# A change to a kernel

A Trainium2 kernel in raw Bass. Each change is traced through the code before it is run; then its result is given, and at the end why.

## The kernel

This version passes the check below. Parts that the changes do not touch are left out, as marked.

~~~python
from contextlib import ExitStack
import concourse.bass as bass
from concourse import mybir
F32 = mybir.dt.float32
F32R = mybir.dt.float32r
BF16 = mybir.dt.bfloat16
ALU = mybir.AluOpType
ACT = mybir.ActivationFunctionType
AX = mybir.AxisListType
P = 128
NB = 4
L = 1024
D = 512
TT = L // P
HALF = TT // 2
KT = D // P
HB = 512
# ... lines 18 to 33 left out
NEG = -1.0e30
# ... lines 35 to 39 left out
NH, NS, HD = 32, 64, 16
PAIRS = NH // 2
# ... lines 42 to 44 left out
TAPS = 4
XZ_BANK = [0, 2, 4, 2, 0, 2, 4, 2]
# ... lines 47 to 52 stand in the diff
    def wait(self, eng, n, k):
        eng.wait_ge(self.sem, n * self.per + (k + 1))
class Chain:
    def __init__(self, eng, sem, per, n):
        self.eng, self.sem, self.per, self.n, self.k = eng, sem, per, n, 0
    def done(self, ins):
        self.k += 1
        ins.then_inc(self.sem, 1)
    def wait(self):
        self.eng.wait_ge(self.sem, self.n * self.per + self.k)
    def link(self, ins):
        self.done(ins)
        self.wait()
    def end(self):
        assert self.k == self.per, (self.sem, self.k, self.per)
def bc(ap, axis, n):
    a = ap.unsqueeze(axis)
    s = list(a.shape)
    s[axis] = n
    return a.broadcast_to(s)
def hybrid_layer(nc, x, Wqkv, bqkv, Wo, bo, W_in, conv_w, conv_b, z_bias, Dskip, W_out,
                 Wr, br, Wd, bd, Wu, bu, out):
    with ExitStack() as ctx:
        def sb(name, shape, dt=F32, at=ctx):
            return at.enter_context(nc.sbuf_tensor(name, shape, dt))
        def sem(name):
            return ctx.enter_context(nc.semaphore(name))
        def signal(name, per):
# ... lines 81 to 86 stand in the diff
        with ExitStack() as c2:
            wo = sb("wo", [P, KT, D], at=c2)
# ... lines 89 to 94 left out
        ident = sb("ident", [P, P])
# ... lines 96 to 98 left out
        tri = sb("tri", [P, P])
        after = sb("after", [P, P], F32R)
        onesr = sb("onesr", [P, P], F32R)
        ones = sb("ones", [P, P])
        before = sb("before", [P, E, E])
        halfs = sb("halfs", [P, TT])
        headof = sb("headof", [P, 2])
# ... lines 106 to 117 left out
        stats = sb("stats", [P, TT, 6])
        mv = sb("mv", [P, TT, 2])
# ... lines 120 to 125 stand in the diff
        s_load = sem("s_load")
        s_pre_act = sem("s_pre_act")
# ... lines 128 to 131 left out
        s_pre_st = sem("s_pre_st")
# ... lines 133 to 137 left out
        s_tick = sem("s_tick")
# ... lines 139 to 145 left out
        wv_lo = signal("wv_lo", 1)
# ... lines 147 to 151 left out
        ln_rstd = signal("ln_rstd", 2)
# ... lines 153 to 162 left out
        qkw_lo = signal("qkw_lo", 1)
# ... lines 164 to 166 left out
        vg_done = signal("vg_done", 1)
# ... lines 168 to 178 left out
        o_scaled = signal("o_scaled", 2)
# ... lines 180 to 189 left out
        al_dve = signal("al_dve", TT)
        sp_act = signal("sp_act", 3)
        a_dve = signal("a_dve", 1)
# ... lines 193 to 195 left out
        xzw_lo = signal("xzw_lo", 2 * KT)
        s_xz = [sem(f"s_xz{i}") for i in range(2)]
        xz_pe = signal("xz_pe", 8)
        xz_act = signal("xz_act", 8)
        xz_dve = signal("xz_dve", 8)
        xt_pe = signal("xt_pe", KT)
        xt_act = signal("xt_act", KT)
# ... lines 203 to 205 left out
        cp_pool = signal("cp_pool", 1)
# ... lines 207 to 222 stand in the diff
        dt_act = signal("dt_act", 1)
# ... lines 224 to 230 stand in the diff
        y_mid = signal("y_mid", 1)
        y_dve = signal("y_dve", 1)
        s_ysave = sem("s_ysave")
# ... lines 234 to 239 stand in the diff
        s_ze = sem("s_ze")
        s_zero = sem("s_zero")
# ... lines 242 to 253 stand in the diff
                eng.sem_inc(s.sem, 1)
        def barrier(eng, b):
            eng.sem_inc(s_tick, 1)
            eng.drain().then_inc(s_bar, 1)
            eng.wait_ge(s_bar, b * 5 + 10)
            eng.sem_inc(s_tick, 1)
        def first_barrier(eng):
            eng.drain().then_inc(s_bar, 1)
            eng.wait_ge(s_bar, 5)
            eng.sem_inc(s_tick, 1)
        with ExitStack() as c:
            tiles = sb("tiles", [P, 2, KT, KT * P], at=c)
            arow = sb("arow", [NH, D], at=c)
            afterf = sb("afterf", [P, P], at=c)
# ... lines 268 to 273 stand in the diff
            VG = sb("VG", [P, TT, P], at=c)
            OT = sb("OT", [P, GROUPS, L], at=c)
# ... lines 276 to 305 left out
        with ExitStack() as c:
            with ExitStack() as c2:
                xT = sb("xT", [P, KT, L], at=c2)
                zs = sb("zs", [P, KT, L], at=c2)
# ... lines 310 to 339 stand in the diff
        etmp2 = LM[:, 2:4, :].rearrange("p a c -> p (a c)")
# ... lines 341 to 351 left out
        def _(sp):
# ... lines 353 to 394 left out
            sp.wait_ge(s_pre_bul, 1)
# ... lines 396 to 402 stand in the diff
            with sp.Fori(0, NB) as b:
                for t in range(TT):
                    sp.wait_ge(s_out[t], b * 16 + 16)
                    sp.dma_start(X[:, t, :], x[bass.ds(b, 1), t * P:(t + 1) * P, :].rearrange("a p d -> p (a d)")).then_inc(s_x[t], 16)
                sp.wait_ge(s_bar, b * 5 + 5)
                sp.sem_inc(s_tick, 1)
# ... lines 409 to 432 left out
                    sp.dma_start(win_raw[:, t % 2, 0, 1].rearrange("p k n -> p (k n)"), in_dram[r]).then_inc(s_xz[t % 2], 16)
# ... lines 434 to 439 stand in the diff
                    xz_weights(t)
                for par in range(2):
                    pair_weights(par, par, 1)
                for t in range(2, 2 * KT + 2):
                    xz_pe.wait(sp, b, t - 1)
                    if t < 2 * KT:
# ... lines 446 to 451 stand in the diff
                        sp.sem_inc(s_tick, 1)
                    y_dve.wait(sp, b * PAIRS + j, 1)
                    for c4 in range(4):
                        sp.dma_start(yt[q * 32:(q + 1) * 32, :].rearrange("p (a c l) -> p a c l", a=2, c=4)[:, :, c4, :],
                                     y1[c4 * 32:(c4 + 1) * 32, :, :]).then_inc(s_ysave, 16)
                for last in (False, True):
                    with (sp.Fori(0, KT - 1) if not last else ExitStack()) as i:
                        m_ = KT - 1 if last else i
                        for q in range(4):
                            j = m_ * 4 + q
                            if not (last and q >= 2):
                                bc_pe.wait(sp, b * PAIRS + j, 2)
                                sp.sem_inc(s_tick, 1)
                                for w in range(2):
                                    pair_weights(j + 2, q % 2, w)
# ... lines 467 to 473 stand in the diff
                sp.sem_inc(s_tick, 1)
# ... lines 475 to 484 left out
        def _(pe):
# ... lines 486 to 569 left out
            with pe.Fori(0, NB) as b:
# ... lines 571 to 670 left out
                row_product(lambda dst, k, t0, first, end:
# ... lines 672 to 677 stand in the diff
                    for k in range(KT):
                        i = three(ps[:, 2 + t % 2, 0:WIN], uh[:, k, tok], ul[:, k, tok],
# ... lines 680 to 682 left out
                def decays():
                    a_dve.wait(pe, b, 1)
                    for at, lhs in ((0, after), (WIN, onesr)):
                        for part, src in enumerate((ah, al)):
# ... lines 687 to 698 stand in the diff
                    i.then_inc(xt_pe.sem, 1)
                for t in range(2 * KT):
                    xzw_lo.wait(pe, b, t + 1)
                    if t == 1:
                        al_dve.wait(pe, b, TT)
                    if t >= 3 and t != 2:
                        xz_dve.wait(pe, b, t - 1 if t % 2 else t - 3)
                    for c in range(2):
                        for k in range(KT):
                            i = three(ps[:, XZ_BANK[t] + c, :], win[:, t % 2, 0, 0, k, :], win[:, t % 2, 0, 1, k, :],
                                      uh[:, k, c * HB:(c + 1) * HB], ul[:, k, c * HB:(c + 1) * HB], k == 0, k == KT - 1)
# ... lines 710 to 715 stand in the diff
                    if w == 0 and c == 0:
                        bcw_lo.wait(pe, n, 1)
                    if c == 0 and not first:
                        bc_dve.wait(pe, n - 1, w + 1)
                    for k in range(KT):
                        i = three(ps[:, 2 * w + c, :], win[:, par, w, 0, k, :], win[:, par, w, 1, k, :],
                                  uh[:, k, c * HB:(c + 1) * HB], ul[:, k, c * HB:(c + 1) * HB],
# ... lines 723 to 801 stand in the diff
                        turn_x(KT - 1)
# ... lines 803 to 814 stand in the diff
                            b * 2 + 1, lambda: gate.wait(pe, b, KT - 1), lambda: gate.wait(pe, b, KT))
# ... lines 816 to 818 left out
        def _(act):
# ... lines 820 to 863 left out
            def pair_hi(n, par, occ):
                act.wait_ge(s_bc[par], occ * 32 + 32)
                act.copy(win[:, par, :, 0], win_raw[:, par, :, 1]).then_inc(bcw_hi.sem, 1)
            with act.Fori(0, NB) as b:
# ... lines 868 to 921 left out
                def wide(bank):
                    return ps[:, bank:bank + 2, :].rearrange("p a c -> p (a c)")
                def tokens_of_x(m):
                    xt_pe.wait(act, b, m + 1)
                    act.copy(Xtok[:, :, m * P:(m + 1) * P],
                             wide(6).rearrange("p (c n) -> p c n", c=NC)).then_inc(xt_act.sem, 1)
                for t in range(2 * KT):
# ... lines 929 to 933 left out
                    else:
                        if t >= 2:
                            xz_dve.wait(act, b, t - 1)
                        act.activation(etmp, wide(XZ_BANK[t]), ACT.Exp, scale=-1.0, bias=nzb[:, m:m + 1]).then_inc(s_ze, 1)
                        act.wait_ge(s_ze, b * KT + (m + 1))
                        act.activation(etmp, etmp, ACT.Identity, bias=1.0).then_inc(xz_act.sem, 1)
                    if t == 1:
# ... lines 941 to 946 stand in the diff
                        xz_hi(t + 2)
                    elif t % 2 == 0:
                        pair_hi(b * PAIRS, 0, b * 8)
                def tap(n, par, w):
                    if w == 0:
                        cp_pool.wait(act, n, 1)
                    bc_pe.wait(act, n, w + 1)
                    act.activation((Bt, Ct)[w][:, par, :], wide(2 * w), ACT.Identity, scale=cpt[:, par, w, TAPS - 1:TAPS],
                                   bias=cpt[:, par, w, TAPS:TAPS + 1]).then_inc(bc_act.sem, 1)
# ... lines 956 to 990 stand in the diff
                        tokens_of_x(KT - 1)
                for last in (False, True):
                    with (act.Fori(0, PAIRS // 2 - 1) if not last else ExitStack()) as i_:
                        j2 = PAIRS // 2 - 1 if last else i_
# ... lines 995 to 1002 left out
        def _(dve):
# ... lines 1004 to 1108 left out
            def wide(bank):
                return ps[:, bank:bank + 2, :].rearrange("p a c -> p (a c)")
            def pair_lo(n, par):
                bcw_hi.wait(dve, n, 1)
                dve.tensor_tensor(win[:, par, :, 1], win_raw[:, par, :, 1], win[:, par, :, 0].bitcast(F32),
                                  ALU.subtract).then_inc(bcw_lo.sem, 1)
            with dve.Fori(0, NB) as b:
# ... lines 1116 to 1184 left out
                dve.tensor_scalar(a_raw[:, :, :], a_raw[:, :, :], 0.0, -1.0, ALU.max, ALU.mult).then_inc(s_ma, 1)
                dve.wait_ge(s_ma, b * 3 + 1)
                dve.tensor_tensor(a_f[:, :, :], a_raw[:, :, :], a_abs[:, :, :], ALU.subtract).then_inc(s_ma, 1)
                dve.wait_ge(s_ma, b * 3 + 2)
# ... lines 1189 to 1194 stand in the diff
                                                     dst[:, k:L], ALU.mult, ALU.add)
# ... lines 1196 to 1238 stand in the diff
                    if ahead:
                        conv_pair(n + 1, 1 - par, 1)
                bcw_lo.wait(dve, b * PAIRS, 1)
# ... lines 1242 to 1244 left out
                def gate_tile(m, n):
                    dve.wait_ge(s_ysave, n * 64 + 128)
                    one = slice(m, m + 1) if isinstance(m, int) else bass.ds(m, 1)
# ... lines 1248 to 1258 left out
                    dve.tensor_tensor(tile(gl), zm, tile(gh).bitcast(F32), ALU.subtract).then_inc(gate.sem, 1)
                for last in (False, True):
                    with (dve.Fori(0, KT - 1) if not last else ExitStack()) as i_:
# ... lines 1262 to 1268 stand in the diff
                        gate_tile(m, b * PAIRS + m * 4 + 3)
# ... lines 1270 to 1273 left out
        def _(pool):
# ... lines 1275 to 1277 left out
            for dst, value in fills:
                a = dst[tuple(slice(None) for _ in dst.shape)]
# ... lines 1280 to 1285 stand in the diff
            def select(dst, pattern, cm, base, op, fill):
                return pool.affine_select(out=dst, in_=dst, compare_op=op, fill=fill, base=base,
                                          pattern=pattern, channel_multiplier=cm)
            select(ident[:, :], [[-1, P]], 1, 0, ALU.not_equal, 1.0).then_inc(s_const, 1)
# ... lines 1290 to 1293 left out
            select(afterf[:, :], [[-1, P]], 1, 0, ALU.is_gt, 0.0).then_inc(s_mask, 1)
            pool.wait_ge(s_mask, len(fills) + 1)
            pool.tensor_copy(after[:, :], afterf[:, :])
# ... lines 1297 to 1302 stand in the diff
                    pool.wait_ge(s_pre_ca, n * 2 + 5)
# ... lines 1304 to 1307 left out
            def until(sig, n, k):
                sig.wait(pool, n, k)
                pool.sem_inc(s_tick, 1)
            def inverse_roots(n):
                for h in range(2):
                    until(ln_var, n, h + 1)
                    hs = slice(h * HALF, (h + 1) * HALF)
# ... lines 1315 to 1320 left out
            with pool.Fori(0, NB) as b:
# ... lines 1322 to 1374 left out
                pool.sem_inc(s_tick, 1)
                def taps_of(n, j, par):
                    pool.tensor_copy(cpt[:, par, 0, :], conv[:, bass.ds(j + KT, 1), :].rearrange("p a k -> p (a k)"))
                    pool.tensor_copy(cpt[:, par, 1, :], conv[:, bass.ds(j + KT + PAIRS, 1), :].rearrange("p a k -> p (a k)")
# ... lines 1379 to 1410 stand in the diff
                        i = pool.tensor_scalar(SB_[:, 1:NC, h, :], Sc[:, h * HD:(h + 1) * HD, 0:NC - 1].rearrange("p q c -> p c q"),
                                               headof[:, h:h + 1], None, ALU.mult)
                    i.then_inc(st_pool.sem, 1)
                    keep(2)
                    keep(3)
                taps_of(b * PAIRS, 0, 0)
                until(xt_act, b, KT)
                for last in (False, True):
                    with (pool.Fori(0, PAIRS // 2 - 1) if not last else ExitStack()) as i_:
                        j2 = PAIRS // 2 - 1 if last else i_
# ... lines 1421 to 1448 left out
~~~

## The check

Each version is built for the chip and then run in the instruction-level simulator with its race detector on. The run must end, and the outputs must be finite and agree with the reference within bounds. A version can fail by a data race, a semaphore race, a deadlock, NaN or inf, wrong values, a read of memory that it has not written, or a refusal by the build. The simulator fills memory that was never written with NaN and refuses most reads of bytes that still belong to an earlier tile.

## Change 1, to the kernel above

~~~diff
--- before.py
+++ after.py
@@ -47,6 +47,9 @@
 NC = L // P
 EPS = 1e-5
 WIN = 256
+GRID = 3072.0
+CROWS = 4 + 4 * 2 * NC
+SEG_BANK = [6, 7, 7, 4]
 class Signal:
     def __init__(self, sem, per):
         self.sem, self.per = sem, per
@@ -81,6 +84,9 @@
             return Signal(sem(name), per)
         in_dram = nc.dram_tensor("in_t", (CONV_TILES + KT, P, KT * P), F32, kind="Internal").ap()
         wout_dram = nc.dram_tensor("wout_t", (P, KT * D), F32, kind="Internal").ap()
+        grid_dram = nc.dram_tensor("grid_t", (CROWS, 2 * L), F32, kind="Internal").ap()
+        cum_dram = nc.dram_tensor("cum_t", (PAIRS, 4, 2 * NC, P), F32, kind="Internal").ap()
+        ed_dram = nc.dram_tensor("ed_t", (NH, NC, P), F32, kind="Internal").ap()
         X = sb("X", [P, TT, D])
         uh = sb("uh", [P, KT, L], F32R)
         ul = sb("ul", [P, KT, L], F32R)
@@ -120,6 +126,7 @@
         veps = sb("veps", [P, TT])
         rstd = sb("rstd", [P, TT])
         xh = sb("xh", [P, 2, D])
+        sl = [sb(f"sl{i}", [CROWS, P], F32R) for i in range(2)]
         ps = ctx.enter_context(nc.psum_tensor("ps", [P, 8, HB], F32))
         s_const = sem("s_const")
         s_mask = sem("s_mask")
@@ -207,16 +214,22 @@
         bc_pe = signal("bc_pe", 2)
         bc_act = signal("bc_act", 2)
         bc_dve = signal("bc_dve", 2)
-        ar_pool = signal("ar_pool", 1)
-        cd_act = signal("cd_act", 1)
+        xd_pool = signal("xd_pool", 1)
+        cm_dve = signal("cm_dve", 1)
+        cm_pe = signal("cm_pe", 1)
+        cm_act = signal("cm_act", 1)
+        cm_low = signal("cm_low", 1)
+        ed_in = signal("ed_in", 1)
+        ed_act = signal("ed_act", 1)
+        s_cumw = sem("s_cumw")
+        s_grid = sem("s_grid")
+        s_cum = [sem(f"s_cum{i}") for i in range(2)]
+        s_ed = [sem(f"s_ed{i}") for i in range(2)]
         xp_pool = signal("xp_pool", 1)
-        seg_pool = signal("seg_pool", 4)
         sel_pool = signal("sel_pool", 4)
         st_pool = signal("st_pool", 1)
         bt_pe = signal("bt_pe", 2)
         bt_act = signal("bt_act", 2)
-        ed_pe = signal("ed_pe", 1)
-        ed_act = signal("ed_act", 1)
         ds_pe = signal("ds_pe", 1)
         ds_act = signal("ds_act", 1)
         dt_pe = signal("dt_pe", 1)
@@ -224,7 +237,7 @@
         scan = signal("scan", 1)
         seg_pe = signal("seg_pe", 4)
         seg_act = signal("seg_act", 4)
-        g_pe = signal("g_pe", 4)
+        g_pe = signal("g_pe", 2)
         m_dve = signal("m_dve", 4)
         yb_pe = signal("yb_pe", 1)
         ya_pe = signal("ya_pe", 1)
@@ -234,6 +247,8 @@
         s_ma = sem("s_ma")
         s_xzc = sem("s_xzc")
         s_bcc = [sem(f"s_bcc{w}") for w in range(2)]
+        s_grid_pool = sem("s_grid_pool")
+        s_grain = sem("s_grain")
         s_gate = sem("s_gate")
         s_kone = sem("s_kone")
         s_bias = sem("s_bias")
@@ -242,12 +257,12 @@
         gate = signal("gate", KT)
         SIGNALS_OF = {
             "vector": [wout_lo, bcw_lo, ln_var, ln_xh, ln_lo, v_done, w_add, pj_lo, a_max, o_copied, o_rec, z_dve, g_in, g_w, u_add,
-                       al_dve, a_dve, xz_dve, bc_dve, scan, m_dve, y_mid, y_dve, gate],
+                       al_dve, a_dve, cm_dve, cm_low, ed_in, xz_dve, bc_dve, scan, m_dve, y_mid, y_dve, gate],
             "scalar": [wout_hi, wv_hi, qkw_hi, xzw_hi, bcw_hi, ln_hi, pj_hi, m_act, ex, g_exp, t_act, sp_act, dc_act, xz_act, xt_act, bc_act,
-                       bt_act, ed_act, ds_act, dt_act, seg_act, cd_act],
-            "gpsimd": [wv_lo, qkw_lo, xzw_lo, ln_rstd, vg_done, o_scaled, cp_pool, ar_pool, xp_pool, seg_pool, sel_pool, st_pool],
+                       bt_act, cm_act, ed_act, ds_act, dt_act, seg_act],
+            "gpsimd": [wv_lo, qkw_lo, xzw_lo, ln_rstd, vg_done, o_scaled, cp_pool, xd_pool, xp_pool, sel_pool, st_pool],
             "tensor": [ln_tp, v_pe, w_pe, pj, a_pe, m_pe, st_pe, pv, z_pe, t_pe, u_pe, al_pe, dc_pe,
-                       xz_pe, xt_pe, bc_pe, bt_pe, ed_pe, ds_pe, dt_pe, seg_pe, g_pe, yb_pe, ya_pe],
+                       xz_pe, xt_pe, bc_pe, bt_pe, cm_pe, ds_pe, dt_pe, seg_pe, g_pe, yb_pe, ya_pe],
         }
         def start(eng, name):
             for s in SIGNALS_OF[name]:
@@ -268,6 +283,7 @@
             wdf = sb("wdf", [P, KT, ZC], at=c)
             buf = sb("buf", [3 * E, D], at=c)
             bul = sb("bul", [3 * E, D], F32R, at=c)
+            grid = sb("grid", [CROWS, 2 * L], at=c)
             rows = X[:, :, :].rearrange("p (a k) d -> p a k d", a=2)
         with ExitStack() as c:
             V = sb("V", [P, TT, D], at=c)
@@ -310,30 +326,37 @@
             gh = sb("gh", [P, KT, L], F32R, at=c)
             gl = sb("gl", [P, KT, L], F32R, at=c)
             Xtok = sb("Xtok", [P, NC, D], at=c)
-            Bt = sb("Bt", [P, 2, L], at=c)
-            Ct = sb("Ct", [P, 2, L], at=c)
-            CD = sb("CD", [P, NC, 2, P], at=c)
             with ExitStack() as c2:
                 a_raw = sb("a_raw", [P, NC, NH], at=c2)
                 a_abs = sb("a_abs", [P, NC, NH], at=c2)
+                a_f = sb("a_f", [P, NC, NH], at=c2)
+                ah = sb("ah", [P, NC, NH], F32R, at=c2)
+                al = sb("al", [P, NC, NH], F32R, at=c2)
+                a_up = sb("a_up", [P, NC, NH], at=c2)
+                a_1 = sb("a_1", [P, NC, 2, PAIRS], at=c2)
+                a_2 = sb("a_2", [P, NC, 2, PAIRS], at=c2)
+            with ExitStack() as c2:
+                sb("a_room", [P, L], at=c2)
+                sb("a_room2", [P, L], at=c2)
+                cums = sb("cums", [P, 4, 2 * P], F32R, at=c2)
+                cum2 = sb("cum2", [P, 2 * P], at=c2)
+                edx = sb("edx", [P, 2 * P], at=c2)
+                eds = sb("eds", [P, 2 * P], at=c2)
+            Bt = sb("Bt", [P, 2, L], at=c)
+            Ct = sb("Ct", [P, 2, L], at=c)
             BT = sb("BT", [P, NC, P], at=c)
             LM = sb("LM", [P, 4, HB], at=c)
-            segh = sb("segh", [P, 2, HB], F32R, at=c)
-            segl = sb("segl", [P, 2, HB], F32R, at=c)
+            sg = [sb(f"sg{i}", [CROWS, 2 * L], F32R, at=c) for i in range(2)]
             cpt = sb("cpt", [P, 2, 2, TAPS + 1], at=c)
             XP = sb("XP", [P, NC, 2, 2, HD], at=c)
             xd = sb("xd", [P, NC, 2, HD], at=c)
-            arep = sb("arep", [P, NC, 2, HD], at=c)
             E0 = sb("E0", [P, 2, HD, NC], at=c)
-            edec = sb("edec", [P, 2, P], at=c)
+            edec = sb("edec", [P, 2, 2, P], at=c)
             dS = sb("dS", [P, 2, P], at=c)
             dT = sb("dT", [P, 2 * HD, NC], at=c)
             Sc = dS[:, :, :].rearrange("p a t -> p (a t)").rearrange("p (q c) -> p q c", c=NC)
             SB_ = sb("SB", [P, NC, 2, HD], at=c)
             y1 = sb("y1", [P, 2, P], at=c)
-            a_f = sb("a_f", [P, NC, NH], at=c)
-            ah = sb("ah", [P, NC, NH], F32R, at=c)
-            al = sb("al", [P, NC, NH], F32R, at=c)
             dec = sb("dec", [P, NC, NH], at=c)
             etot = sb("etot", [P, NC, NH], at=c)
         etmp = LM[:, 0:2, :].rearrange("p a c -> p (a c)")
@@ -396,7 +419,9 @@
             sp.dma_start(bu3[2 * E:3 * E, :].bitcast(F32), bul[2 * E:3 * E, :].bitcast(F32)).then_inc(s_pre_st, 16)
             sp.wait_ge(s_pre_act, KT)
             sp.dma_start(wout_dram, wo[:, :, :].rearrange("p k n -> p (k n)")).then_inc(s_pre_st, 16)
-            sp.wait_ge(s_pre_st, 16 * 2)
+            sp.wait_ge(s_grid_pool, 5)
+            sp.dma_start(grid_dram, grid[:, :]).then_inc(s_pre_st, 16)
+            sp.wait_ge(s_pre_st, 16 * 3)
             first_barrier(sp)
             for t in range(TT):
                 sp.sem_inc(s_out[t], 16)
@@ -434,6 +459,35 @@
                 def pair_weights(j, par, w):
                     sp.dma_start(win_raw[:, par, w, 1].rearrange("p k n -> p (k n)"),
                                  in_dram[bass.ds(j + (KT + w * PAIRS), 1)].rearrange("a p f -> p (a f)")).then_inc(s_bc[par], 16)
+                def store_decays():
+                    cm_low.wait(sp, b, 1)
+                    for c4 in range(4):
+                        for h in range(2):
+                            rows_ = slice(c4 * NH + h * PAIRS, c4 * NH + (h + 1) * PAIRS)
+                            sp.dma_start(cum_dram.rearrange("j r (h e f) t -> j r h f e t", h=2, f=4)[:, :, h, c4],
+                                         cums[rows_, :, :].bitcast(F32).rearrange("p r (e t) -> p r e t", e=2)).then_inc(s_cumw, 16)
+                    ed_act.wait(sp, b, 1)
+                    for c4 in range(4):
+                        for h in range(2):
+                            rows_ = slice(c4 * NH + h * PAIRS, c4 * NH + (h + 1) * PAIRS)
+                            sp.dma_start(ed_dram.rearrange("(j h) (e f) t -> j h f e t", h=2, f=4)[:, h, c4],
+                                         eds[rows_, :].rearrange("p (e t) -> p e t", e=2)).then_inc(s_cumw, 16)
+                def pair_cums(j, par):
+                    one = bass.ds(j, 1)
+                    for g in range(2):
+                        at = g * (2 + 4 * NC)
+                        sp.dma_start(sg[par][at:at + 2, :].bitcast(F32),
+                                     cum_dram[one, 2 * g:2 * g + 2, :, :].rearrange("j r k t -> (j r) (k t)")).then_inc(s_cum[par], 16)
+                        sp.dma_start(sl[par][at + 2:at + 2 + 4 * NC, :].bitcast(F32),
+                                     cum_dram[one, 2 * g:2 * g + 2, :, :].rearrange("j r k t -> (j r k) t")).then_inc(s_cum[par], 16)
+                def pair_decay(j, par):
+                    two = bass.ds(j * 2, 2)
+                    for c4 in range(4):
+                        for h in range(2):
+                            at = c4 * 32 + h * HD
+                            src = ed_dram[bass.ds(j * 2 + h, 1), :, :].rearrange("h (e f) t -> h f e t", f=4)[:, c4]
+                            sp.dma_start(edec[at:at + HD, par, :, :],
+                                         src.rearrange("h e t -> (h e) t").partition_broadcast(HD)).then_inc(s_ed[par], 16)
                 for par in range(2):
                     sp.wait_ge(s_pre_out[par], 5 * 16)
                 for t in range(2):
@@ -446,6 +500,17 @@
                         xz_weights(t)
                     else:
                         pair_weights(t - 2 * KT, t % 2, 0)
+                    if t == 2:
+                        for par in range(2):
+                            sp.dma_start(sg[par][:, :].bitcast(F32), grid_dram).then_inc(s_grid, 16)
+                    if t == 4:
+                        store_decays()
+                    if t == 6:
+                        sp.wait_ge(s_cumw, b * 256 + 256)
+                        sp.wait_ge(s_grid, b * 32 + 32)
+                        pair_cums(0, 0)
+                        for par in range(2):
+                            pair_decay(par, par)
                 def save_y(j, q):
                     if q == 0:
                         gate.wait(sp, b, m_)
@@ -467,7 +532,11 @@
                             elif q == 2:
                                 bc_pe.wait(sp, b * PAIRS + j, 2)
                                 sp.dma_start(wout_raw, wout_dram.rearrange("p (k n) -> p k n", k=KT)).then_inc(s_wout, 16)
+                            if not (last and q == 3):
+                                pair_cums(j + 1, (q + 1) % 2)
                             save_y(j, q)
+                            if not (last and q >= 2):
+                                pair_decay(j + 2, q % 2)
                 sp.wait_ge(s_ysave, b * (PAIRS * 64) + (PAIRS * 64 + 64))
                 w_pe.wait(sp, b * 2 + 1, TT)
                 first_weights()
@@ -672,6 +741,8 @@
                             pe.matmul(dst, OT[:, k, t0:t0 + P], wo[:, k, :], start=first, stop=end),
                             b * 2, lambda: o_scaled.wait(pe, b * 8 + 5, 2), lambda: o_scaled.wait(pe, b * 8 + 7, 2))
                 experts(b * 4 + 1, b * 2)
+                def quarter(c):
+                    return slice((c % 4) * 32, (c % 4 + 1) * 32), slice((c // 4) * P, (c // 4 + 1) * P)
                 def decay_logits(t, tok):
                     if t >= 2:
                         al_dve.wait(pe, b, t - 1)
@@ -687,12 +758,21 @@
                             i = pe.matmul(ps[:, 6, at:at + NC * NH], lhs[:, :], src[:, :, :].rearrange("p c h -> p (c h)"),
                                           start=(part == 0), stop=(part == 1))
                     i.then_inc(dc_pe.sem, 1)
+                def sums():
+                    cm_dve.wait(pe, b, 1)
+                    for k, src in enumerate((a_1, a_2)):
+                        for c in range(NC):
+                            rows_, cols = quarter(c)
+                            i = pe.matmul(ps[rows_, 7, cols.start + k * 2 * P:cols.stop + k * 2 * P], src[:, c, :, :].rearrange("p h j -> p (h j)"), tri[:, :],
+                                          start=True, stop=True)
+                    i.then_inc(cm_pe.sem, 1)
                 def turn_x(t):
                     xz_dve.wait(pe, b, 2 * t + 2)
                     if t >= 1:
                         xt_act.wait(pe, b, t)
                     else:
                         dc_act.wait(pe, b, 1)
+                        ed_in.wait(pe, b, 1)
                     for c in range(NC):
                         i = pe.transpose(ps[:, 6 + c // 4, (c % 4) * P:(c % 4 + 1) * P],
                                          xT[:, t, c * P:(c + 1) * P], ident[:, :])
@@ -710,6 +790,7 @@
                     i.then_inc(xz_pe.sem, 1)
                     if t == 1:
                         decays()
+                        sums()
                     elif t >= 2 and t % 2 == 0:
                         turn_x(t // 2 - 1)
                 def project_half(n, occ, par, w, c, first=False):
@@ -723,79 +804,74 @@
                                   k == 0, k == KT - 1)
                     if c:
                         i.then_inc(bc_pe.sem, 1)
-                def quarter(c):
-                    return slice((c % 4) * 32, (c % 4 + 1) * 32), slice((c // 4) * P, (c // 4 + 1) * P)
-                def mix(n, par, ahead):
+                def mix(n, par, ahead, occ):
                     def project_ahead(w, c):
                         if ahead is not None:
                             project_half(n + 1, ahead, 1 - par, w, c)
                     def segment(q):
-                        seg_pool.wait(pe, n, q + 1)
-                        if q == 1:
-                            ed_act.wait(pe, n, 1)
-                        if q >= 2:
-                            seg_act.wait(pe, n, q - 1)
-                        for part, src in enumerate((segh, segl)):
-                            i = pe.matmul(ps[:, 4 + 3 * (q % 2), :], after[:, :],
-                                          src[:, q % 2, :], start=(part == 0), stop=(part == 1))
-                        i.then_inc(seg_pe.sem, 1)
-                    def inner(q):
                         if q == 0:
-                            cd_act.wait(pe, n, 1)
-                        if q == 1:
+                            pe.wait_ge(s_cum[par], occ * 64 + 64)
+                        elif q == 1:
+                            bt_act.wait(pe, n, 2)
+                        elif q == 2:
+                            seg_act.wait(pe, n, 2)
+                        else:
                             dt_act.wait(pe, n, 1)
-                        if q >= 2:
-                            m_dve.wait(pe, n, q - 1)
-                        for c in (2 * q, 2 * q + 1):
-                            i = pe.matmul(ps[:, 5 + q % 2, (c % 2) * WIN:(c % 2 + 1) * WIN], Bt[:, par, c * P:(c + 1) * P],
-                                          CD[:, c, :, :].rearrange("p h t -> p (h t)"), start=True, stop=True)
+                        at = (q % 2) * L + (q // 2) * HB
+                        pe.matmul(ps[:, SEG_BANK[q], :], sl[par][:, :], sg[par][:, at:at + HB],
+                                  start=True, stop=True).then_inc(seg_pe.sem, 1)
+                    def inner(half):
+                        if half == 0:
+                            bc_dve.wait(pe, n, 2)
+                            seg_act.wait(pe, n, 1)
+                        else:
+                            m_dve.wait(pe, n, 2)
+                        for k in range(4):
+                            tok = slice((half * 4 + k) * P, (half * 4 + k + 1) * P)
+                            for h in range(2):
+                                hs = slice(h * NS, (h + 1) * NS)
+                                i = pe.matmul(ps[:, 5 + h, k * P:(k + 1) * P], Bt[hs, par, tok], Ct[hs, par, tok],
+                                              start=True, stop=True)
                         i.then_inc(g_pe.sem, 1)
                     project_ahead(0, 0)
                     bc_dve.wait(pe, n, 1)
                     y_dve.wait(pe, n, 0)
                     for c in range(NC):
-                        i = pe.transpose(ps[:, 4 + c // 4, (c % 4) * P:(c % 4 + 1) * P], Bt[:, par, c * P:(c + 1) * P], ident[:, :])
+                        i = pe.transpose(ps[:, 4 + 3 * (c // 4), (c % 4) * P:(c % 4 + 1) * P], Bt[:, par, c * P:(c + 1) * P], ident[:, :])
                         if c % 4 == 3:
                             i.then_inc(bt_pe.sem, 1)
-                    ar_pool.wait(pe, n, 1)
+                    segment(0)
+                    project_ahead(0, 1)
+                    bt_act.wait(pe, n, 2)
+                    xd_pool.wait(pe, n, 1)
                     for c in range(NC):
                         rows_, cols = quarter(c)
-                        i = pe.matmul(ps[rows_, 7, cols], arep[:, c, :, :].rearrange("p h q -> p (h q)"), tri[:, :], start=True, stop=True)
-                    i.then_inc(ed_pe.sem, 1)
-                    project_ahead(0, 1)
-                    bt_act.wait(pe, n, 2)
-                    for c in range(NC):
-                        rows_, cols = quarter(c)
-                        i = pe.matmul(ps[rows_, 6, cols], xd[:, c, :, :].rearrange("p h q -> p (h q)"), BT[:, c, :], start=True, stop=True)
+                        i = pe.matmul(ps[rows_, 4, cols], xd[:, c, :, :].rearrange("p h q -> p (h q)"), BT[:, c, :], start=True, stop=True)
                     i.then_inc(ds_pe.sem, 1)
-                    segment(0)
                     inner(0)
                     segment(1)
-                    project_ahead(1, 0)
                     ds_act.wait(pe, n, 1)
                     for a in range(2):
-                        i = pe.transpose(ps[:, 6, a * P:(a + 1) * P], dS[:, a, :], ident[:, :])
+                        i = pe.transpose(ps[:, 4, (2 + a) * P:(3 + a) * P], dS[:, a, :], ident[:, :])
                     i.then_inc(dt_pe.sem, 1)
+                    project_ahead(1, 0)
                     segment(2)
+                    segment(3)
                     inner(1)
-                    segment(3)
-                    inner(2)
-                    inner(3)
                     project_ahead(1, 1)
-                    seg_act.wait(pe, n, 3)
+                    seg_act.wait(pe, n, 4)
                     st_pool.wait(pe, n, 1)
                     for c in range(NC):
                         rows_, cols = quarter(c)
                         i = pe.matmul(ps[rows_, 4, cols], SB_[:, c, :, :].rearrange("p h q -> p (h q)"), Ct[:, par, c * P:(c + 1) * P], start=True, stop=True)
                     i.then_inc(yb_pe.sem, 1)
-                    seg_act.wait(pe, n, 4)
                     m_dve.wait(pe, n, 4)
                     xp_pool.wait(pe, n, 1)
                     for c in range(NC):
                         rows_, cols = quarter(c)
                         for h in range(2):
                             i = pe.matmul(ps[rows_, 7, cols], XP[:, c, h, :, :].rearrange("p g q -> p (g q)"),
-                                          LM[:, c // 2, ((c % 2) * 2 + h) * P:((c % 2) * 2 + h + 1) * P], start=(h == 0), stop=(h == 1))
+                                          LM[:, (c // 4) * 2 + h, (c % 4) * P:(c % 4 + 1) * P], start=(h == 0), stop=(h == 1))
                     i.then_inc(ya_pe.sem, 1)
                 for w in range(2):
                     if w:
@@ -803,12 +879,13 @@
                         xz_dve.wait(pe, b, 2 * KT)
                     for c in range(2):
                         project_half(b * PAIRS, b * 8, 0, w, c, first=True)
+                xt_act.wait(pe, b, KT)
                 for last in (False, True):
                     with (pe.Fori(0, PAIRS // 2 - 1) if not last else ExitStack()) as i_:
                         j2 = PAIRS // 2 - 1 if last else i_
                         for par in range(2):
                             n = b * PAIRS + j2 * 2 + par
-                            mix(n, par, None if last and par else b * 8 + j2 + par)
+                            mix(n, par, None if last and par else b * 8 + j2 + par, b * 8 + j2)
                 wout_lo.wait(pe, b, 1)
                 row_product(lambda dst, k, t0, first, end:
                             three(dst, gh[:, k, t0:t0 + P], gl[:, k, t0:t0 + P], woh[:, k, :], wol[:, k, :], first, end),
@@ -941,6 +1018,14 @@
                         dc_pe.wait(act, b, 1)
                         act.activation(dec[:, :, :].rearrange("p c h -> p (c h)"), ps[:, 6, 0:NC * NH], ACT.Exp)
                         act.activation(etot[:, :, :].rearrange("p c h -> p (c h)"), ps[:, 6, WIN:WIN + NC * NH], ACT.Exp).then_inc(dc_act.sem, 1)
+                        cm_pe.wait(act, b, 1)
+                        act.copy(cums[:, 0, :], ps[:, 7, 0:2 * P])
+                        act.copy(cums[:, 2, :], ps[:, 7, 2 * P:4 * P])
+                        act.copy(cum2[:, :], ps[:, 7, 2 * P:4 * P]).then_inc(cm_act.sem, 1)
+                    elif t == 2:
+                        ed_in.wait(act, b, 1)
+                        act.activation(eds[:, :], edx[:, :], ACT.Exp).then_inc(ed_act.sem, 1)
+                        tokens_of_x(m - 1)
                     elif t >= 2 and t % 2 == 0:
                         tokens_of_x(m - 1)
                     if t + 2 < 2 * KT:
@@ -956,35 +1041,29 @@
                 def mix(n, par, ahead, later):
                     for a in range(2):
                         bt_pe.wait(act, n, a + 1)
-                        act.copy(BT[:, a * 4:(a + 1) * 4, :], ps[:, 4 + a, :].rearrange("p (c n) -> p c n", c=4)).then_inc(bt_act.sem, 1)
-                    ed_pe.wait(act, n, 1)
-                    act.activation(edec[:, :, :].rearrange("p a t -> p (a t)"), ps[:, 7, 0:2 * P], ACT.Exp).then_inc(ed_act.sem, 1)
-                    bc_dve.wait(act, n, 2)
-                    for h in range(2):
-                        i = act.activation(CD[:, :, h, :], Ct[:, par, :].rearrange("p (c t) -> p c t", t=P),
-                                           ACT.Copy, scale=headof[:, h:h + 1])
-                    i.then_inc(cd_act.sem, 1)
+                        act.copy(BT[:, a * 4:(a + 1) * 4, :], ps[:, 4 + 3 * a, :].rearrange("p (c n) -> p c n", c=4)).then_inc(bt_act.sem, 1)
+                    def segment(q):
+                        seg_pe.wait(act, n, q + 1)
+                        act.activation(LM[:, q, :], ps[:, SEG_BANK[q], :], ACT.Exp).then_inc(seg_act.sem, 1)
+                    segment(0)
+                    if later is not None:
+                        pair_hi(n + 2, par, later)
                     if ahead:
                         tap(n + 1, 1 - par, 0)
                     ds_pe.wait(act, n, 1)
-                    act.copy(dS[:, :, :].rearrange("p a t -> p (a t)"), ps[:, 6, 0:2 * P]).then_inc(ds_act.sem, 1)
-                    def segment(q):
-                        seg_pe.wait(act, n, q + 1)
-                        act.activation(LM[:, q, :], ps[:, 4 + 3 * (q % 2), :], ACT.Exp).then_inc(seg_act.sem, 1)
-                    segment(0)
+                    act.copy(dS[:, :, :].rearrange("p a t -> p (a t)"), ps[:, 4, 0:2 * P]).then_inc(ds_act.sem, 1)
                     segment(1)
                     dt_pe.wait(act, n, 1)
                     for a in range(2):
                         i = act.copy(dT[:, :, a * 4:(a + 1) * 4].rearrange("p q f -> p f q"),
-                                     ps[:, 6, a * P:(a + 1) * P].rearrange("p (f q) -> p f q", f=4))
+                                     ps[:, 4, (2 + a) * P:(3 + a) * P].rearrange("p (f q) -> p f q", f=4))
                     i.then_inc(dt_act.sem, 1)
-                    if later is not None:
-                        pair_hi(n + 2, par, later)
                     segment(2)
                     segment(3)
                     if ahead:
                         tap(n + 1, 1 - par, 1)
                 pair_hi(b * PAIRS + 1, 1, b * 8)
+                act.wait_ge(s_cumw, b * 256 + 256)
                 for w in range(2):
                     tap(b * PAIRS, 0, w)
                     if w == 0:
@@ -1189,6 +1268,13 @@
                 dve.tensor_copy(ah[:, :, :], a_f[:, :, :]).then_inc(s_ma, 1)
                 dve.wait_ge(s_ma, b * 3 + 3)
                 dve.tensor_tensor(al[:, :, :], a_f[:, :, :], ah[:, :, :].bitcast(F32), ALU.subtract).then_inc(a_dve.sem, 1)
+                def by_pair(a):
+                    return a[:, :, :].rearrange("p c (j h) -> p c h j", h=2)
+                dve.tensor_scalar(a_up[:, :, :], a_f[:, :, :], GRID, None, ALU.add).then_inc(s_grain, 1)
+                dve.wait_ge(s_grain, b * 2 + 1)
+                dve.tensor_scalar(a_1[:, :, :, :], by_pair(a_up), -GRID, None, ALU.add).then_inc(s_grain, 1)
+                dve.wait_ge(s_grain, b * 2 + 2)
+                dve.tensor_tensor(a_2[:, :, :, :], by_pair(a_f), a_1[:, :, :, :], ALU.subtract).then_inc(cm_dve.sem, 1)
                 def taps(dst, src, par_of, ticks, sig):
                     for k in range(1, TAPS):
                         i = dve.scalar_tensor_tensor(dst[:, k:L], src[:, 0:L - k], par_of(TAPS - 1 - k),
@@ -1196,43 +1282,62 @@
                         if k < TAPS - 1:
                             ticks.link(i)
                     i.then_inc(sig.sem, 1)
+                def low_sums():
+                    cm_act.wait(dve, b, 1)
+                    dve.tensor_tensor(cums[:, 1, :], ps[:, 7, 0:2 * P], cums[:, 0, :].bitcast(F32), ALU.subtract)
+                    dve.tensor_tensor(cums[:, 3, :], cum2[:, :], cums[:, 2, :].bitcast(F32), ALU.subtract).then_inc(cm_low.sem, 1)
+                    dve.tensor_tensor(edx[:, :], ps[:, 7, 0:2 * P], cum2[:, :], ALU.add).then_inc(ed_in.sem, 1)
                 ch = Chain(dve, s_xzc, 12, b)
                 for t in range(2 * KT):
                     m = t // 2
                     xz_act.wait(dve, b, t + 1)
                     if t % 2:
                         taps(xT[:, m, :], wide(XZ_BANK[t]), lambda k: conv[:, m, k:k + 1], ch, xz_dve)
+                        if t == 1:
+                            low_sums()
                     else:
                         ch.link(dve.reciprocal(etmp2, etmp))
                         dve.scalar_tensor_tensor(zs[:, m, :], wide(XZ_BANK[t]), zb[:, m:m + 1], etmp2,
                                                  ALU.add, ALU.mult).then_inc(xz_dve.sem, 1)
                 ch.end()
+                def conv_tap(n, par, w, k):
+                    if k == 1:
+                        bc_act.wait(dve, n, w + 1)
+                    else:
+                        dve.wait_ge(s_bcc[w], n * 2 + (k - 1))
+                    dst, at = (Bt, Ct)[w], TAPS - 1 - k
+                    dve.scalar_tensor_tensor(dst[:, par, k:L], wide(2 * w)[:, 0:L - k], cpt[:, par, w, at:at + 1],
+                                             dst[:, par, k:L], ALU.mult, ALU.add).then_inc(
+                                                 bc_dve.sem if k == TAPS - 1 else s_bcc[w], 1)
                 def conv_pair(n, par, w):
-                    ch = Chain(dve, s_bcc[w], 2, n)
-                    bc_act.wait(dve, n, w + 1)
-                    taps((Bt, Ct)[w][:, par, :], wide(2 * w), lambda k: cpt[:, par, w, k:k + 1], ch, bc_dve)
-                    ch.end()
-                def mix(n, par, ahead, later):
+                    for k in range(1, TAPS):
+                        conv_tap(n, par, w, k)
+                def mix(n, par, occ, ahead, later):
                     def masked(q):
-                        g_pe.wait(dve, n, q + 1)
+                        g_pe.wait(dve, n, q // 2 + 1)
                         sel_pool.wait(dve, n, q + 1)
                         dve.tensor_tensor(LM[:, q, :], ps[:, 5 + q % 2, :], LM[:, q, :], ALU.mult).then_inc(m_dve.sem, 1)
+                    if later:
+                        pair_lo(n + 2, par)
+                    masked(0)
                     if ahead:
-                        conv_pair(n + 1, 1 - par, 0)
-                    masked(0)
+                        conv_tap(n + 1, 1 - par, 0, 1)
+                    masked(1)
                     dt_act.wait(dve, n, 1)
                     xp_pool.wait(dve, n, 1)
                     dve.tensor_tensor_scan(Sc[:, :, :].rearrange("p q c -> p (q c)"), E0[:, :, :, :].rearrange("p h q c -> p (h q c)"),
                                            dT[:, :, :].rearrange("p q c -> p (q c)"), 0.0, ALU.mult, ALU.add).then_inc(scan.sem, 1)
-                    masked(1)
+                    if ahead:
+                        conv_tap(n + 1, 1 - par, 0, 2)
                     masked(2)
-                    if later:
-                        pair_lo(n + 2, par)
                     masked(3)
+                    if ahead:
+                        conv_tap(n + 1, 1 - par, 0, 3)
                     yb_pe.wait(dve, n, 1)
+                    dve.wait_ge(s_ed[par], occ * 128 + 128)
                     dve.wait_ge(s_ysave, n * 64 + 64)
                     y1f = y1[:, :, :].rearrange("p a t -> p (a t)")
-                    dve.tensor_tensor(y1f, ps[:, 4, 0:2 * P], edec[:, :, :].rearrange("p a t -> p (a t)"), ALU.mult).then_inc(y_mid.sem, 1)
+                    dve.tensor_tensor(y1f, ps[:, 4, 0:2 * P], edec[:, par, :, :].rearrange("p a t -> p (a t)"), ALU.mult).then_inc(y_mid.sem, 1)
                     y_mid.wait(dve, n, 1)
                     ya_pe.wait(dve, n, 1)
                     dve.tensor_tensor(y1f, ps[:, 7, 0:2 * P], y1f, ALU.add).then_inc(y_dve.sem, 1)
@@ -1262,7 +1367,7 @@
                         m = KT - 1 if last else i_
                         for q in range(4):
                             n = b * PAIRS + m * 4 + q
-                            mix(n, q % 2, not (last and q == 3), not (last and q >= 2))
+                            mix(n, q % 2, b * 8 + m * 2 + q // 2, not (last and q == 3), not (last and q >= 2))
                             if last and q == 2:
                                 wout_hi.wait(dve, b, 1)
                                 dve.tensor_tensor(wol, wout_raw, woh[:, :, :].bitcast(F32), ALU.subtract).then_inc(wout_lo.sem, 1)
@@ -1280,6 +1385,9 @@
                 if dst is onesr:
                     a = a.bitcast(F32)
                 pool.memset(a, value).then_inc(s_mask, 1)
+            pool.memset(grid[:, :], 0.0).then_inc(s_grid_pool, 1)
+            for par in range(2):
+                pool.memset(sl[par][:, :].bitcast(F32), 1.0)
             pool.memset(wdr[:, :, 2 * ZC:].bitcast(F32), 0.0)
             pool.memset(waw[:, :, 2 * NH:].bitcast(F32), 0.0)
             pool.wait_ge(s_mask, len(fills))
@@ -1297,6 +1405,10 @@
             select(headof[:, 0:1], [[0, 1]], -1, NS - 1, ALU.is_ge, 0.0)
             select(headof[:, 1:2], [[0, 1]], 1, -NS, ALU.is_ge, 0.0)
             select(before[:, :, :], [[1, E], [-1, E]], 0, 0, ALU.is_gt, 0.0).then_inc(s_const, 1)
+            blocks = grid[:, :].rearrange("p (k t) -> p k t", t=P)
+            for i in range(4):
+                pool.wait_ge(s_grid_pool, i + 1)
+                select(blocks, [[-1, 2 * NC], [0, P]], 1, -(2 + 2 * NC * i + 2 * (i // 2)), ALU.not_equal, -1.0).then_inc(s_grid_pool, 1)
             with pool.Fori(0, 5) as i:
                 for par in range(2):
                     n = i * 2 + par
@@ -1379,32 +1491,19 @@
                                      ).then_inc(cp_pool.sem, 1)
                 def mix(n, j, par):
                     two = bass.ds(j * 2, 2)
-                    until(yb_pe, n, 0)
-                    pool.tensor_copy(arep[:, :, :, :], bc(a_f[:, :, two], 3, HD))
+                    until(ds_pe, n, 0)
                     pool.tensor_tensor(xd[:, :, :, :], Xtok[:, :, bass.ds(j * 2 * HD, 2 * HD)].rearrange("p c (h q) -> p c h q", h=2),
-                                       bc(dec[:, :, two], 3, HD), ALU.mult).then_inc(ar_pool.sem, 1)
-                    def segment(q):
-                        if q >= 2:
-                            until(seg_pe, n, q - 1)
-                        for k, (dst, src) in enumerate(((segh, ah), (segl, al))):
-                            i = pool.tensor_tensor(dst[:, q % 2, :].rearrange("p (c h t) -> p c h t", c=2, h=2),
-                                                   bc(src[:, 2 * q:2 * q + 2, two].bitcast(F32), 3, P),
-                                                   bc(bc(tri[:, :], 1, 2), 1, 2), ALU.mult)
-                        i.then_inc(seg_pool.sem, 1)
+                                       bc(dec[:, :, two], 3, HD), ALU.mult).then_inc(xd_pool.sem, 1)
                     def keep(q):
                         until(seg_act, n, q + 1)
                         v = LM[:, q, :].rearrange("p (c t) -> p c t", t=P)
                         pool.affine_select(out=v, in_=v, compare_op=ALU.is_ge, fill=0.0, base=0,
                                            pattern=[[0, 4], [1, P]], channel_multiplier=-1).then_inc(sel_pool.sem, 1)
-                    segment(0)
-                    segment(1)
                     until(ya_pe, n, 0)
                     for h in range(2):
                         pool.tensor_copy(XP[:, :, h, h, :], Xtok[:, :, bass.ds(j * 2 * HD + h * HD, HD)])
                     pool.tensor_copy(E0[:, :, :, :], bc(etot[:, :, two].rearrange("p c h -> p h c"), 2, HD)).then_inc(xp_pool.sem, 1)
-                    segment(2)
                     keep(0)
-                    segment(3)
                     keep(1)
                     until(scan, n, 1)
                     for h in range(2):
~~~

### Trace

1. The diff, in order.
- Constants `GRID`, `CROWS` = 4 + 4·2·8 = 68, `SEG_BANK = [6, 7, 7, 4]`.
- DRAM `grid_dram`, `cum_dram`, `ed_dram`; SBUF `sl[0..1]`.
- Signals: `ar_pool`, `cd_act`, `seg_pool`, `ed_pe` go. `xd_pool`, `cm_*`, `ed_in`, `s_cumw`, `s_grid`, `s_cum`, `s_ed`, `s_grid_pool`, `s_grain` come. `g_pe` has 2 per pair.
- Buffers: `grid`; `a_*` and `cums`/`cum2`/`edx`/`eds` overlap `Bt`/`Ct`; `sg`; `edec` is doubled; `CD`, `segh`, `segl`, `arep` go.
- SP: grid store, `store_decays`, `pair_cums`, `pair_decay`.
- PE: `sums` in bank 7; new `mix` order on banks 4 to 7.
- ACT: copies of sums, `eds`, segment exps. DVE: split `a_1`/`a_2`, `low_sums`, `conv_tap`. Pool: grid selects, shorter `mix`.

2. Does the grid match the rows? `pair_cums` puts g=0 at `sg` rows 0–1 and `sl` rows 2–33, and g=1 (`at` = 34) at `sg` 34–35 and `sl` 36–67. The select bases are 2, 18, 36, 52, each over 16 blocks, giving -1 where p = base + k. The other `sl` rows (0, 1, 34, 35) hold the memset 1.0. The product is cum[k,t] - cum[k,s]. Every row is written: `sg` whole by `grid_dram`, `sl` whole by memset. The selects wait 1 to 4 and SP waits 5; `s_pre_st` waits 48 for three DMAs. The setup memsets are ahead of the pool's drain in `first_barrier`.

3. Do the layouts agree? `sums` puts chunk c at partitions (c%4)·32 + h·16 + j, columns (c//4)·128. The store goes to k = h·8 + e·4 + f = h·8 + c. A segment reads column (q%2)·1024 + (q//2)·512, so h = q%2, half = q//2. `inner` writes bank 5+h with four chunks, `masked` reads bank 5+q%2, and `ya` reads `LM[:, (c // 4) * 2 + h, ...]`. All four agree. `edec` rows c4·32 + h·16 with [16, 2, 128] agree with y1.

4. Are the overlapping buffers safe? `a_*` is eight times 1024 B, offsets 0–8191, equal to `Bt`. `a_room` and `a_room2` are 8192, then `cums` at 8192–12287, `cum2`, `edx`, `eds` to 15359, inside `Ct`. The first `Bt` write follows `bc_pe`, which PE raises after `decays` and `sums`; MATMULs complete in program order as the Trainium skill's tensor engine page states, and DVE's last `a_*` access is before `cm_dve`. The first `Ct` write follows `act.wait_ge(s_cumw, b * 256 + 256)`; 16 DMAs of 16 make 256, and `store_decays` waits on both `cm_low` and `ed_act`. Overlaps with earlier phases' tensors depend on left-out lines.

5. Counts. `s_cum[par]`: 4 DMAs, 64 per pair, eight pairs per b; PE waits occ·64+64 with occ = b·8+j2: 64, 128, ..., 512 for b=0. `s_ed`: 8 DMAs, 128, occ·128+128. `s_grid`: 32 per b. `s_bcc[w]`: two per n, waits n·2+1 and n·2+2. All signals appear in `SIGNALS_OF` once.

6. May `pair_cums(j+1)` overwrite `sg` still read? SP has waited `bc_pe` of pair j at 2, raised by `project_ahead(1, 1)` of mix j-1, after segment 3 of j-1, the last reader of that parity. For the last group, q=2 waits too and q=3 issues none. `pair_decay(j+2)` follows `save_y(j)`, which waits `y_dve` of j, after `edec` was read. Only one pair is in flight per semaphore. Closed.

7. Banks in `mix`. Transposes in 4 and 7 follow `y_dve` of n-1. Segment 0 in bank 6 follows the same wait (masked 3 done), for the first pair the new `xt_act.wait(pe, b, KT)`. `ds` in 4 follows `bt_act` 2; segment 1 in 7 likewise. `inner(0)` waits `seg_act` 1, so ACT has left bank 6. `dt` in 4 waits `ds_act`; segment 2 in 7 waits `seg_act` 2; segment 3 in 4 waits `dt_act`; `inner(1)` waits `m_dve` 2; `yb` waits `seg_act` 4; `ya` waits `m_dve` 4. The two row tiles of `inner` go to banks 5 and 6, so they share no bank. In the earlier phase, `turn_x(0)` waits `ed_in`, after both ACT's and DVE's reads of bank 7.

8. Were waits lost on Pool? `until(yb_pe, n, 0)` went, and `SB_` is rewritten; `until(ya_pe, n, 0)` remains, and `ya` follows `yb` on PE. `xd` is guarded by `ds_pe` of n-1. `E0` is behind the previous `scan` wait. Closed.

9. Deadlock, a middle pair. PE: bcw_lo n+1 (DVE in mix n-1), transposes, segment 0, `project_ahead(0, 1)`, then `bt_act`. ACT: BT, segment 0, `pair_hi(n+2)` (SP weights need `bc_pe` of n and, behind `save_y`, `y_dve` of n-1, which PE has already passed), tap 0 of n+1 (already projected), dS. DVE: `pair_lo`, masked 0, tap 1, masked 1 (Pool keep 1, ACT segment 1), scan, masked 2 and 3. `inner(1)` needs masked 1 only. Pool reaches `st_pool` before keep 2. In the xz phase, SP at t=4 needs ACT's t=2, whose weights are already out. No cycle is seen.

10. DVE dependencies: a_up to a_1 to a_2 wait `s_grain` b·2+1 and b·2+2. `edx` has one PSUM input and `cum2` from SBUF, which obeys the PSUM page's single PSUM tensor input on VectorE. `a_1` is a multiple of 2^-12, so its sums are exact before the high/low split. Values hold.

11. Exponent above the diagonal: the old product gave 0 there; the new one gives cum[t]-cum[s] > 0 for t < s. The printed lines make `a_f` = -max(..) minus another term, softplus-like; at about 0.7 per token, 127 tokens give about 88, near fp32 overflow. An inf could enter `LM`. `keep(q)` replaces those entries by fill 0.0, a selection, before `masked(q)`, which waits `sel_pool` q+1. No inf reaches a product; only a check on intermediates would see it, and the logits' size is not printed.

12. Space: `sg` 16384, `sl` 1024, `edec` 1024 come; `CD` 8192, `segh`/`segl` 8192, `arep` 1024 and `a_f`/`ah`/`al` 3072 go, so this phase shrinks. The first phase gains `grid`, 8192, with a total not printed.

13. Forecast: synchronisation, banks and layouts close. The riskiest new access is the unmasked exp into `LM`, closed by the `affine_select` of `keep` ahead of `sel_pool.wait(dve, n, q + 1)`. A pass is expected, with overflow on the way as the main remaining risk.

Verdict before the run: it passes the check (chance of passing: 69 in 100).

### Result

The version produced NaN or inf.

~~~text
NonfiniteError: dt.float32@ps_set+3072:[[4096, 128], [1, 512]]_acted has 67 nonfinite elements, 0.10223388671875%
~~~

## Trying a fix

Step 11 found this fault. Offset 3072 with 512 columns is bank 6, `SEG_BANK[0]`; the 67 nonfinite elements come from `ACT.Exp` in ACT's `segment(0)`, before `keep`. Banks 7 and 4 share the slip, so the exponent must be capped at 0 before every segment's exponential.

~~~diff
--- before.py
+++ after.py
@@ -254,4 +254,5 @@
         s_bias = sem("s_bias")
         s_ze = sem("s_ze")
+        s_cap = sem("s_cap")
         s_zero = sem("s_zero")
         gate = signal("gate", KT)
@@ -1045,5 +1046,7 @@
                     def segment(q):
                         seg_pe.wait(act, n, q + 1)
-                        act.activation(LM[:, q, :], ps[:, SEG_BANK[q], :], ACT.Exp).then_inc(seg_act.sem, 1)
+                        act.activation(LM[:, q, :], ps[:, SEG_BANK[q], :], ACT.Relu, scale=-1.0).then_inc(s_cap, 1)
+                        act.wait_ge(s_cap, n * 4 + (q + 1))
+                        act.activation(LM[:, q, :], LM[:, q, :], ACT.Exp, scale=-1.0).then_inc(seg_act.sem, 1)
                     segment(0)
                     if later is not None:
~~~

Relu of the negated sum, negated again inside Exp, gives exp(min(x, 0)), at most 1; on and below the diagonal x is at most 0 up to rounding, so kept values stand. `s_cap` rises four times per pair and orders the in-place read. `seg_act` still follows the last access to bank and `LM`. No buffer is added. The main risk is a wrong value or race that the early stop hid. Chance of passing: 80 in 100.

The patched version passed the check.

The run confirms that with every segment's exponent capped at 0 the check passes; the patched version was not run on a chip. The patch removes the overflow at an added ACT instruction and wait per segment. By the code it changes only `LM` entries that `keep` replaces with 0.0, up to rounding, so it quiets the check and leaves the outputs as they were. "`seg_act` still follows the last access to bank and `LM`" holds for ACT alone: `keep`, `masked` and `ya` use `LM` later. An additive mask accumulated by PE in the same banks could serve instead.

## Why change 1 failed

The stated check decides: it fails a version for NaN or inf without limiting that to outputs, and the run stopped on an intermediate result. Before the change, `tri`-masked decays times `after` gave exponent 0 above the diagonal.

By the code, a chip would likely be unharmed (not run): `keep` selects rather than multiplies, and `masked` waits on `sel_pool`. The Trainium skill's ScalarE page says that exp overflows far positive.

The trace in hindsight. Step 11 holds: it found the place and the arithmetic, and its "only a check on intermediates would see it" is what happened. Step 13 went wrong: it called the exp "closed by the `affine_select` of `keep`" and expected a pass. That treated a check on intermediates as hypothetical, although the stated check lists "NaN or inf" as a failure of its own, beside the demand that the outputs be finite.

The estimate sat at the limit of fp32 and the printed lines set no bound on the logits, so overflow deserved more weight than a residual risk.

To carry over. When a change moves a causal mask from before an exponential to after it, ask whether the exponent over the masked half can overflow. If it can, bound it where the check rejects inf on the way or where the later mask multiplies instead of selecting. If the check rejects inf on the way, a later fill with 0.0 does not help.
